# A change to a kernel

A Trainium2 kernel in raw Bass. Each change is traced through the code before it is run; then its result is given, and at the end why.

## The inputs

The reference program's inputs, by name, type and shape:

~~~text
x: float32 [4, 512, 512]
fside_BxSxS_0: float32 [4, 512, 512]
cond_512: float32 [4, 128]
L0_cond_w: float32 [512]
L0_cond_u: float32 [512]
L0_attn_Wq: float32 [512, 512]
L0_attn_Wk: float32 [512, 512]
L0_attn_Wv: float32 [512, 512]
L0_attn_Wg: float32 [512, 512]
L0_attn_Wo: float32 [512, 512]
L0_attn_gamma: float32 [512]
L0_attn_beta: float32 [512]
L0_cond2_w: float32 [512]
L0_cond2_u: float32 [512]
L0_ffn_gate_weight: float32 [16, 512]
L0_ffn_e_score_correction_bias: float32 [16]
L0_ffn_gate_proj: float32 [16, 352, 512]
L0_ffn_up_proj: float32 [16, 352, 512]
L0_ffn_down_proj: float32 [16, 512, 352]
L0_ffn_shared_gate_w: float32 [704, 512]
L0_ffn_shared_up_w: float32 [704, 512]
L0_ffn_shared_down_w: float32 [512, 704]
L1_cond_w: float32 [512]
L1_cond_u: float32 [512]
L1_attn_W_in: float32 [2192, 512]
L1_attn_W_theta: float32 [32, 512]
L1_attn_W_lambda: float32 [16, 512]
L1_attn_W_out: float32 [512, 1024]
L1_attn_B_bias: float32 [1, 64]
L1_attn_C_bias: float32 [1, 64]
L1_attn_A_log: float32 [16]
L1_attn_D_param: float32 [16]
L1_attn_dt_bias: float32 [16]
L1_cond2_w: float32 [512]
L1_cond2_u: float32 [512]
L1_ffn_gate_w: float32 [2048, 512]
L1_ffn_up_w: float32 [2048, 512]
L1_ffn_down_w: float32 [512, 2048]
~~~

## The kernel

This version passes the check below. Parts that the changes do not touch are left out, as marked.

~~~python
from contextlib import ExitStack
import concourse.bass as bass
from concourse import mybir
import numpy as np
F32 = mybir.dt.float32
F32R = mybir.dt.float32r
BF16 = mybir.dt.bfloat16
U32 = mybir.dt.uint32
ALU = mybir.AluOpType
ACT = mybir.ActivationFunctionType
AX = mybir.AxisListType
P = 128
NB, T, D = 4, 512, 512
NC = D // P
NT = T // P
LAYERS = 4
GH, GK = 16, 32
HPC = P // GK
NE, EI, NSH = 16, 352, 2
ST = -(-NSH * EI // P)
MT = ST + NE * EI // P
GUW, DW = 2 * NC * P, D
WSLOTS = 4
SH, SP_, SN = 16, 64, 64
DI = SH * SP_
FI = 2048
FB = FI // 512
QB = 32
MAGIC = 12582912.0
TWO_PI = (6.28125, float(np.float32(2 * np.pi - 6.28125)),
          2 * np.pi - 6.28125 - float(np.float32(2 * np.pi - 6.28125)))
class Event:
    def __init__(self, sem, per, unit=1, before=0):
        self.sem, self.per, self.unit, self.before = sem, per, unit, before
    def at(self, b, k):
        return (b * self.per + k + self.before) * self.unit
def constant_table():
# ... lines 38 to 62 left out
    parts["low16"] = np.tile(np.tril(np.ones((NE, NE)), -1).reshape(1, -1), (P, 1))
    parts["low4"] = np.tile(np.tril(np.ones((4, 4)), -1).reshape(1, -1), (P, 1))
    parts["eps"] = np.tile(np.array([[1e-5, 1.1920929e-07, 1.0, 0.0]]), (P, 1))
    at, n = {}, 0
    for k, v in parts.items():
        at[k] = (n, v.shape[1])
        n += v.shape[1]
    return at, np.concatenate(list(parts.values()), 1).astype(np.float32)
def value_selectors():
    selv = np.zeros((P, GK, HPC, GK), np.float32)
    for h in range(HPC):
        for v in range(GK):
            selv[h * GK + v, v, h, :] = 1.0
    return selv.reshape(P, -1)
def expert_rows():
    sel = np.zeros((3, NE, NE * EI), np.float32)
    for e in range(NE):
        sel[:, e, e * EI:(e + 1) * EI] = 1.0
    return sel.reshape(3 * NE, -1)
def build(nc, A, out, scratch_fq, scratch_mx):
    cat, ctab = constant_table()
    ctx = ExitStack()
    with ctx:
        def sb(name, cols, parts=P):
            return ctx.enter_context(nc.sbuf_tensor("sb_" + name, [parts, cols], F32))
        def ev(name, per, unit=1, before=0):
            return Event(ctx.enter_context(nc.semaphore(name)), per, unit, before)
        banks = [ctx.enter_context(nc.psum_tensor(f"bank{i}", [P, 512], F32)) for i in range(8)]
        def bank(i, rows=P):
            return banks[i][0:rows, :]
        passed = ctx.enter_context(nc.semaphore("passed"))
        def hold(eng):
            eng.sem_inc(passed, 1)
        const = sb("const", ctab.shape[1])
        def cst(name, rows=P):
            a, n = cat[name]
            return const[0:rows, a:a + n]
        eps_ln, eps_rms, one = (const[:, cat["eps"][0] + i:cat["eps"][0] + i + 1] for i in range(3))
        xT = sb("xT", NC * T)
        hT = sb("hT", NC * T)
        R = [sb(f"ratio{i}", NC * T) for i in range(LAYERS)]
        small = sb("small", 1024)
        pos = [0]
        def carve(n, parts=P):
            pos[0] += n
            return small[0:parts, pos[0] - n:pos[0]]
        wu = carve(LAYERS * 2 * NC)
        wu4 = wu.rearrange("p (l a c) -> p l a c", l=LAYERS, a=2)
        condT = carve(NB)
        tf = carve(NB)
        dscale = carve(NB)
        oscale = carve(NB + 1)
        dec0 = carve(LAYERS * NC)
        decay = carve((NB + 1) * LAYERS * NC)
        decay_b = carve(2 * LAYERS * NC)
        osc_b = carve(2)
        comb = carve(NT * NE)
# ... lines 120 to 132 left out
        WCOLS = 17408
        work = sb("work", WCOLS)
        def w(a, n, parts=P):
            assert a + n <= WCOLS, (a, n)
            return work[0:parts, a:a + n]
        RCOLS = 12288
        parts = ctx.enter_context(nc.sbuf_tensor("sb_parts", [P, RCOLS], F32R))
        selv_r = ctx.enter_context(nc.sbuf_tensor("sb_selv_r", [P, GK * P], F32R))
# ... lines 141 to 144 left out
        x_copied = ev("x_copied", 1)
        stored = ev("stored", 1, 16, 1)
        setup_pe = ev("setup_pe", 0)
        setup_act = ev("setup_act", 0)
        setup_dve = ev("setup_dve", 0)
        ld_f = [ev(f"ld_f{i}", 4, 16, 2) for i in range(2)]
        r_min = ev("r_min", 8, 1, 4)
        r_exp = ev("r_exp", 8, 1, 4)
        r_min2 = ev("r_min2", 8, 1, 4)
        r_exp2 = ev("r_exp2", 8, 1, 4)
        r_done = ev("r_done", 8, 1, 4)
        sig_ready = ev("sig_ready", LAYERS * NC)
        h_ready = ev("h_ready", LAYERS)
        x_ready = ev("x_ready", LAYERS * NC)
        prep_ld = [ev(f"prep_ld{i}", 0, 16) for i in range(4)]
        prep_v = ev("prep_v", 0)
        prep_q = ev("prep_q", 0)
        prep_t = ev("prep_t", 0)
        prep_c = ev("prep_c", 0)
        prep_st = [ev(f"prep_st{i}", 0, 16) for i in range(2)]
        ld_gw = ev("ld_gw", NC, 16)
        g_proj = ev("g_proj", NC)
        g_evac = ev("g_evac", NC)
        g_vlo = ev("g_vlo", NC)
        NS = NC * GK
# ... lines 170 to 173 left out
        NG = GK // 4
# ... lines 175 to 205 left out
        ld_sw = ev("ld_sw", 4, 16)
        ld_so = ev("ld_so", 2, 16)
        s_proj = ev("s_proj", 1)
        s_sq = ev("s_sq", 1)
# ... lines 210 to 240 left out
        s_st = ev("s_st", NT - 1)
        s_state = ev("s_state", NT - 1)
        s_gx = ev("s_gx", NT)
        s_dx = ev("s_dx", NT)
        s_xdec = ev("s_xdec", NT - 1)
        s_sdec = ev("s_sdec", NT - 1)
        s_y = ev("s_y", NT)
        s_yss = ev("s_yss", NT)
        s_yr = ev("s_yr", NT)
        s_yn = ev("s_yn", NT)
        s_tr = ev("s_tr", NT)
        s_ynT = ev("s_ynT", NT)
        s_out = ev("s_out", 1)
        ld_fw = [ev(f"ld_fw{s}", 2, 16) for s in range(2)]
        f_tx = ev("f_tx", NT)
        f_qx = ev("f_qx", NT)
        f_tq = ev("f_tq", NT)
        f_xT = ev("f_xT", NT)
        f_gate = ev("f_gate", NT * FB)
        f_mul = ev("f_mul", NT * FB)
        f_gu = ev("f_gu", NT * FB)
        f_silu = ev("f_silu", NT * FB)
        f_q = ev("f_q", NT * FB)
        f_tr = ev("f_tr", NT * FB)
        f_hT = ev("f_hT", NT * FB)
# ... lines 266 to 268 left out
        NSB, NPB = 3, 6
# ... lines 270 to 286 left out
        def split_slots(at, n):
            return [[parts[:, at + (2 * s + i) * n:at + (2 * s + i + 1) * n] for i in range(2)] for s in range(2)]
        guw = split_slots(0, GUW)
        dnw = split_slots(4096, DW)
# ... lines 291 to 294 left out
        fch = [w(13824 + s * T, T) for s in range(2)]
        def ch(ap, c):
            return ap[:, c * T:(c + 1) * T]
        block = ctx.enter_context(nc.Block())
        NIN, NQV = 4, 3
# ... lines 300 to 305 left out
        NFQ, NMX = 26, 48
        NPREP = NFQ + NMX
        wzx = big[:, 0:8192].rearrange("p (m c o) -> p m c o", m=4, c=NC)
        wout = big[:, 8192:12288].rearrange("p (m c o) -> p m c o", m=2, c=4)
        wm6 = w(14912, 1024).rearrange("p (c o) -> p c o", c=NC)
        ynT = w(0, 8 * T)
        ynT8 = ynT.rearrange("p (i t) -> p i t", i=8)
        xh = [w(4096 + k * 1024, 1024) for k in range(NT)]
        o = 8192
        Xd = w(o, 1024)
        Md = w(o + 1024, 1024).rearrange("p (s n) -> p s n", s=2)
        Xg = [w(o + 2048, 1024), w(14272, 1024)]
        Yt = [w(o + 3072, 1024), w(15296, 1024)]
        state = w(o + 4096, 1024, SN)
        tm = w(13312, NT * 3 * SH).rearrange("p (k a h) -> p k a h", k=NT, a=3)
        Btm = w(13504, NT * SN).rearrange("p (k n) -> p k n", k=NT)
        Gm = w(13760, NT * P).rearrange("p (k n) -> p k n", k=NT)
        Dx = w(16320, 1024)
# ... lines 324 to 350 left out
        def r3(ap, n):
            return ap.rearrange("p (a n) -> p a n", n=n)
        def store_prepared(sp, i):
            s = i % 2
            sp.wait_ge(prep_c.sem, i + 1)
            src = r3(pt_[s], P)
            if i < NFQ:
                dst = scratch_fq[i // 4][:, :, (i % 4) * P:(i % 4 + 1) * P]
            else:
                k = i - NFQ
                dst = scratch_mx[k // 12][(k // 4) % 3][:, :, (k % 4) * P:(k % 4 + 1) * P]
            sp.dma_start(dst, src).then_inc(prep_st[s].sem, 16)
        def load_f(sp, n, f_row):
            sp.dma_start(fch[n % 2], f_row[n % NC]).then_inc(ld_f[n % 2].sem, 16)
        f_next = A["fT"][1:NB + 1]
        x_next = A["xT"][1:NB + 1]
        @block.sync
        def _(sp):
            sp.sem_inc(stored.sem, 16)
            for dst, src in ((const[:, :], A["consts"]), (condT, A["condT"]),
                             (wu, A["wu"]), (gb, A["gb"]), (gwT, A["gwT"]),
                             (gate_bias, A["gate_bias"].rearrange("(a n) -> a n", a=1).to_broadcast([P, NE])),
                             (bcb, A["bc_bias"]), (alog, A["A_log"].rearrange("(a n) -> a n", n=1)),
                             (dtb, A["dt_bias"].rearrange("(a n) -> a n", n=1)),
                             (Dbc, A["D_param"].rearrange("(a n) -> a n", a=1).to_broadcast([P, SH]))):
                sp.dma_start(dst, src).then_inc(ld_const.sem, 16)
            load_f(sp, 4, A["fT"][0])
            load_f(sp, 5, A["fT"][0])
            for i in range(NPREP):
                s = i % NIN
                if i >= NIN:
                    sp.wait_ge(prep_q.sem, i - NIN + 1)
                sp.dma_start(pin[s], A["w_fq"][i] if i < NFQ else A["w_mx"][i - NFQ]).then_inc(prep_ld[s].sem, 16)
                if i >= 3:
                    store_prepared(sp, i - 3)
# ... lines 386 to 395 left out
            sp.dma_start(gw, A["w_qkvg"][0]).then_inc(ld_gw.sem, 16)
            sp.dma_start(r3(xnext, T), A["xT"][0]).then_inc(ld_x.sem, 16)
            with sp.Fori(0, NB) as b:
                sp.wait_ge(h_ready.sem, h_ready.at(b, 1))
                sp.dma_start(wo, A["wo"]).then_inc(ld_wo.sem, 16)
                for c in range(1, NC):
# ... lines 402 to 404 left out
                for j in range(MT):
# ... lines 406 to 419 left out
                    if j % 6 == 5 and 2 <= n < 8:
                        sp.wait_ge(r_done.sem, r_done.at(b, n - 1))
                        load_f(sp, n, A["fT"][b] if n < NC else f_next[b])
                sp.wait_ge(m_down.sem, m_down.at(b, MT))
                for m in (2, 3, 0, 1):
                    sp.dma_start(wzx[:, m, :, :], scratch_fq[m]).then_inc(ld_sw.sem, 16)
                for m in range(2):
                    sp.dma_start(wout[:, m, :, :], scratch_fq[4 + m]).then_inc(ld_so.sem, 16)
                for ib in range(FB):
                    s = ib % 2
                    if ib == 0:
                        sp.wait_ge(s_xz.sem, s_xz.at(b, NT * 4))
                    elif ib == 1:
                        sp.wait_ge(s_out.sem, s_out.at(b, 1))
                    else:
                        sp.wait_ge(f_down.sem, f_down.at(b, ib - 1))
                    sp.dma_start(fw[s], scratch_mx[ib].rearrange("m p c o -> p m c o")).then_inc(ld_fw[s].sem, 16)
                sp.dma_start(r3(xnext, T), x_next[b]).then_inc(ld_x.sem, 16)
                sp.wait_ge(f_gu.sem, f_gu.at(b, NT * FB))
                sp.dma_start(gw, A["w_qkvg"][0]).then_inc(ld_gw.sem, 16)
                sp.wait_ge(x_ready.sem, x_ready.at(b, LAYERS * NC))
                sp.dma_start(out[b], r3(xT[:, :], T)).then_inc(stored.sem, 16)
            sp.wait_ge(stored.sem, 16 * (NB + 1))
            sp.wait_ge(ld_x.sem, 16 * (NB + 1))
            sp.wait_ge(ld_gw.sem, 16 * (NB * NC + 1))
        @block.tensor
        def _(pe):
# ... lines 447 to 456 left out
            with pe.Fori(0, NB) as b:
                def project(m, k):
                    return pe.matmul(bank(m), gw[:, m, k, :], ch(hT, k), start=(k == 0), stop=(k == NC - 1))
                def chunk(c):
                    u = b * NC + c
# ... lines 462 to 486 left out
                def reduce_group(c, g):
                    u = b * NC + c
                    pe.wait_ge(g_prod.sem, u * GK + 4 * g + 5)
                    if g == 0:
                        pe.wait_ge(y_evac.sem, u + 1)
                        hold(pe)
                    red = cst("red")[:, (7 - g) * HPC:(15 - g) * HPC]
                    for j in range(4):
                        mm = pe.matmul(bank(4)[32 * j:32 * j + 32, :], red, Pb[(c * GK + 4 * g + j) % NPB],
                                       start=(g == 0), stop=(g == NG - 1))
                    mm.then_inc(g_red.sem, 1)
                pe.wait_ge(h_ready.sem, h_ready.at(b, 1))
                hold(pe)
                pe.wait_ge(ld_gw.sem, ld_gw.at(b, 1))
# ... lines 501 to 507 left out
                for k in range(NC):
                    mm = pe.matmul(bank(0), cst("avg_d"), ch(yT, k), start=(k == 0), stop=(k == NC - 1))
                mm.then_inc(ln_mean.sem, 1)
                pe.wait_ge(ln_sq.sem, ln_sq.at(b, 1))
# ... lines 512 to 520 left out
                mm.then_inc(o_done.sem, 1)
                pe.wait_ge(h_ready.sem, h_ready.at(b, 2))
                for t in range(NT):
                    for k in range(NC):
# ... lines 525 to 528 left out
                def three(dst, lhs, rhs, first, last):
                    pe.matmul(dst, lhs[0], rhs[0], start=first, stop=False)
                    pe.matmul(dst, lhs[0], rhs[1], start=False, stop=False)
                    return pe.matmul(dst, lhs[1], rhs[0], start=False, stop=last)
                def project_in(j, which, dst):
                    for k in range(NC):
                        a = (which * NC + k) * P
                        mm = three(dst, [x[:, a:a + P] for x in guw[j % 2]], [ch(x, k) for x in hsp],
                                   k == 0, k == NC - 1)
                    return mm
                def down(j):
                    pe.wait_ge(m_dlo.sem, m_dlo.at(b, j + 1))
                    pe.wait_ge(m_inter.sem, m_inter.at(b, j + 1))
                    for oc in range(NC):
                        mm = three(bank(oc), [x[:, oc * P:(oc + 1) * P] for x in dnw[j % 2]], isp[j % 2],
                                   j == 0, j == MT - 1)
                    mm.then_inc(m_down.sem, 1)
# ... lines 546 to 566 left out
                down(MT - 1)
                pe.wait_ge(h_ready.sem, h_ready.at(b, 3))
                pe.wait_ge(ld_sm.sem, ld_sm.at(b, 1))
                for i, (a, n) in enumerate(((0, 64), (64, 64), (128, 128))):
                    for k in range(NC):
                        mm = pe.matmul(bank(i, n), wm6[:, k, a:a + n], ch(hT, k), start=(k == 0), stop=(k == NC - 1))
                mm.then_inc(s_proj.sem, 1)
                pe.wait_ge(ld_sw.sem, ld_sw.at(b, 4))
                idn = cst("ident")
                for i in range(NT * 4):
# ... lines 577 to 608 left out
                    for kk in range(NC):
                        mm = pe.matmul(bank(6 + i % 2), ch(hT, kk)[:, k * P:(k + 1) * P], wzx[:, m, kk, :],
                                       start=(kk == 0), stop=(kk == NC - 1))
                    mm.then_inc(s_xz.sem, 1)
                pe.wait_ge(s_silu.sem, s_silu.at(b, NT * 4))
                pe.wait_ge(s_gm.sem, s_gm.at(b, 1))
                def cs_bcast(k, g):
                    for hh in range(4):
                        h = g * 4 + hh
                        mm = pe.matmul(bank(5 + g % 2)[:, hh * P:(hh + 1) * P], cst("selh", SH)[:, h * P:(h + 1) * P],
                                       cst_[:, k * P:(k + 1) * P], start=True, stop=True)
                    mm.then_inc(s_csb.sem, 1)
                def diagonal(k, g):
                    pe.wait_ge(s_m.sem, s_m.at(b, k * 4 + g + 1))
                    for hh in range(4):
                        h = g * 4 + hh
                        mm = pe.matmul(bank(h // 8)[:, (h % 8) * SP_:(h % 8 + 1) * SP_],
                                       Md[:, g % 2, hh * P:(hh + 1) * P],
                                       Xg[k % 2][:, h * SP_:(h + 1) * SP_], start=True, stop=True)
                    mm.then_inc((s_yd if g == 3 else s_mu).sem, 1)
                def y_transposes(k):
                    pe.wait_ge(s_yn.sem, s_yn.at(b, k + 1))
                    for i in range(8):
                        mm = pe.transpose(bank(2 + i // 4)[:, (i % 4) * P:(i % 4 + 1) * P],
                                          Yt[k % 2][:, i * P:(i + 1) * P], idn)
                    mm.then_inc(s_tr.sem, 1)
                for k in range(NT):
                    t = slice(k * P, (k + 1) * P)
                    if k:
                        pe.wait_ge(s_y.sem, s_y.at(b, k))
                    for h in range(2):
                        col = slice(h * 512, (h + 1) * 512)
                        mm = pe.matmul(bank(h), cst("shift"), xh[k][:, col], start=True, stop=(k == 0))
                        if k:
                            mm = pe.matmul(bank(h), cst("edge"), xh[k - 1][:, col], start=False, stop=True)
                    mm.then_inc(s_shift.sem, 1)
                    cs_bcast(k, 0)
                    cs_bcast(k, 1)
                    pe.wait_ge(s_diff.sem, s_diff.at(b, k * 4 + 1))
                    cs_bcast(k, 2)
                    pe.wait_ge(s_xg.sem, s_xg.at(b, k + 1))
                    diagonal(k, 0)
                    pe.wait_ge(s_diff.sem, s_diff.at(b, k * 4 + 2))
                    cs_bcast(k, 3)
                    diagonal(k, 1)
                    if k:
                        y_transposes(k - 1)
                    if k:
                        pe.wait_ge(s_ynT.sem, s_ynT.at(b, k))
                        pe.wait_ge(s_state.sem, s_state.at(b, k))
                    else:
                        pe.wait_ge(s_tmc.sem, s_tmc.at(b, 1))
                    for h in range(2):
                        mm = pe.matmul(bank(2 + h), BCn[:, 1, t], state[:, h * 512:(h + 1) * 512],
                                       start=True, stop=True)
                    mm.then_inc(s_yo.sem, 1)
                    diagonal(k, 2)
                    diagonal(k, 3)
                    if k < NT - 1:
                        pe.wait_ge(s_xdec.sem, s_xdec.at(b, k + 1))
                        for h in range(2):
                            mm = pe.matmul(bank(4 + 3 * h, SN), Btm[:, k, :], Xd[:, h * 512:(h + 1) * 512],
                                           start=True, stop=True)
                        mm.then_inc(s_st.sem, 1)
                pe.wait_ge(s_y.sem, s_y.at(b, NT))
                y_transposes(NT - 1)
                pe.wait_ge(ld_so.sem, ld_so.at(b, 2))
                pe.wait_ge(s_ynT.sem, s_ynT.at(b, NT))
                for oc in range(NC):
                    for i in range(8):
                        mm = pe.matmul(bank(oc), wout[:, i // 4, i % 4, oc * P:(oc + 1) * P], ch(ynT, i),
                                       start=(i == 0), stop=(i == 7))
                mm.then_inc(s_out.sem, 1)
                pe.wait_ge(h_ready.sem, h_ready.at(b, 4))
                def x_transpose(t):
                    if t:
                        pe.wait_ge(f_qx.sem, f_qx.at(b, t))
                    for c in range(NC):
                        mm = pe.transpose(bank(7)[:, c * P:(c + 1) * P], ch(hT, c)[:, t * P:(t + 1) * P], idn)
                    mm.then_inc(f_tx.sem, 1)
                def xq_transpose(t):
                    pe.wait_ge(f_qx.sem, f_qx.at(b, t + 1))
                    if t == 1:
                        pe.wait_ge(f_xT.sem, f_xT.at(b, 1))
                    elif t > 1:
                        pe.wait_ge(f_hT.sem, f_hT.at(b, t - 1))
                    for c in range(NC):
                        mm = pe.transpose(bank(6)[:, c * P:(c + 1) * P], fqx[t % 2][:, c * P:(c + 1) * P], idn)
                    mm.then_inc(f_tq.sem, 1)
                x_transpose(0)
                xq_transpose(0)
                x_transpose(1)
                def f_transposes(i):
                    pe.wait_ge(f_q.sem, f_q.at(b, i + 1))
                    if i < NT - 1:
                        pe.wait_ge(f_xT.sem, f_xT.at(b, i + 2))
                    else:
                        pe.wait_ge(f_hT.sem, f_hT.at(b, i))
                    for c in range(4):
                        mm = pe.transpose(bank(6)[:, c * P:(c + 1) * P], fq[i % 2][:, c * P:(c + 1) * P], idn)
                    mm.then_inc(f_tr.sem, 1)
                def f_downs(ib):
                    pe.wait_ge(f_hT.sem, f_hT.at(b, (ib + 1) * NT))
                    for oc in range(NC):
                        for i in range(4):
                            mm = pe.matmul(bank(oc), fw[ib % 2][:, 2, i, oc * P:(oc + 1) * P], hqT[ib % 2][:, i, :],
                                           start=(ib == 0 and i == 0), stop=(ib == FB - 1 and i == 3))
                    mm.then_inc(f_down.sem, 1)
# ... lines 717 to 744 left out
        def ratio_exps(act, b, n, second):
            if second:
                act.wait_ge(r_min2.sem, r_min2.at(b, n + 1))
                act.activation(eup[:, T:2 * T], fmin_u, ACT.Exp).then_inc(r_exp2.sem, 1)
            else:
                act.wait_ge(r_min.sem, r_min.at(b, n + 1))
                act.activation(ekp[:, T:2 * T], fmin_e, ACT.Exp)
                act.activation(eup[:, T:2 * T], fmin_u, ACT.Exp).then_inc(r_exp.sem, 1)
        @block.scalar
        def _(act):
            act.sem_inc(y_evac.sem, 1)
            act.wait_ge(setup_pe.sem, 1)
            act.activation(tf, bank(0)[:, 0:NB], ACT.Sigmoid)
            act.wait_ge(ld_const.sem, 16 * 10)
            act.activation(dec0.rearrange("p (l c) -> p l c", l=LAYERS), wu4[:, :, 0, :], ACT.Exp)
            act.activation(negA, alog, ACT.Exp)
            act.drain()
# ... lines 762 to 777 left out
            with act.Fori(0, NB) as b:
                def sigmoids(i, src):
                    for c in range(NC):
                        if i:
                            act.wait_ge(x_ready.sem, x_ready.at(b, (i - 1) * NC + c + 1))
                        act.activation(ch(hT, c), ch(src, c), ACT.Sigmoid).then_inc(sig_ready.sem, 1)
                act.wait_ge(ld_x.sem, ld_x.at(b, 0))
                sigmoids(0, xnext)
                act.wait_ge(stored.sem, stored.at(b, 0))
                act.activation(xT[:, :], xnext, ACT.Copy).then_inc(x_copied.sem, 1)
                def evacuate(c):
                    s = c % 2
                    act.wait_ge(g_proj.sem, g_proj.at(b, c + 1))
                    if c >= 2:
                        act.wait_ge(g_prod.sem, g_prod.at(b, (c - 1) * GK))
                    act.activation(vhi[s], bank(2), ACT.Copy)
                    act.activation(ag[s], bank(3), ACT.Sigmoid)
                    act.activation(kg[s], bank(1), ACT.Copy)
                    act.activation(qg[s], bank(0), ACT.Copy, scale=float(GK) ** -0.5).then_inc(g_evac.sem, 1)
                evacuate(0)
                for c in range(NC):
                    if c + 1 < NC:
                        evacuate(c + 1)
                    act.wait_ge(g_red.sem, g_red.at(b, (c + 1) * NG))
                    act.activation(ch(yT, c), bank(4), ACT.Copy).then_inc(y_evac.sem, 1)
                act.wait_ge(ln_cent.sem, ln_cent.at(b, 1))
                act.activation(ysq, yT, ACT.Square).then_inc(ln_sq.sem, 1)
# ... lines 805 to 807 left out
                def gu_hi(j):
                    act.wait_ge(ld_mw[j % WSLOTS].sem, ld_mw[j % WSLOTS].at(b, j // WSLOTS + 1))
                    if j >= 2:
                        act.wait_ge(m_up.sem, m_up.at(b, j - 1))
                    i = j - ST
                    if i >= 0:
                        act.wait_ge(ld_ms[i % WSLOTS].sem, ld_ms[i % WSLOTS].at(b, i // WSLOTS + 1))
                        act.activation(mselb[i % 2], msel[i % WSLOTS], ACT.Copy)
                    act.activation(guw[j % 2][0], mraw[j % WSLOTS][:, 0:GUW], ACT.Copy).then_inc(m_guhi.sem, 1)
                gu_hi(0)
                act.wait_ge(h_ready.sem, h_ready.at(b, 2))
                act.activation(hsp[0], hT[:, :], ACT.Copy).then_inc(m_hhi.sem, 1)
                act.wait_ge(m_logit.sem, m_logit.at(b, 1))
                act.activation(comb, bank(7)[:, 0:NT * NE], ACT.Sigmoid).then_inc(m_score.sem, 1)
                for j in range(MT):
                    act.wait_ge(m_gate.sem, m_gate.at(b, j + 1))
# ... lines 824 to 840 left out
                    act.activation(isp[j % 2][0], inter, ACT.Copy).then_inc(m_ihi.sem, 1)
                sigmoids(2, xT)
                act.wait_ge(s_proj.sem, s_proj.at(b, 1))
                act.activation(vt, bank(2)[64:64 + SH, :], ACT.Copy).then_inc(s_raw.sem, 1)
# ... lines 845 to 847 left out
                act.activation(th, bank(2, SN), ACT.Copy)
                act.activation(lamt, bank(2)[96:96 + SH, :], ACT.Sigmoid).then_inc(s_th.sem, 1)
                act.wait_ge(s_v.sem, s_v.at(b, 1))
                act.activation(nab, nab, ACT.Exp)
                act.drain()
                act.activation(nab, nab, ACT.Ln, bias=one[0:SH, :]).then_inc(s_ln.sem, 1)
                for i in range(NT * 4):
# ... lines 855 to 871 left out
                    if i % 4 < 2:
                        q = act.activation(xh[k][:, h * 512:(h + 1) * 512], bank(6 + h), ACT.Silu)
                    else:
                        q = act.activation(ynT8[:, 4 * h:4 * h + 4, k * P:(k + 1) * P], r3(bank(6 + h), P), ACT.Silu)
                    q.then_inc(s_silu.sem, 1)
                def decay_exp(k, g):
                    act.wait_ge(s_diff.sem, s_diff.at(b, k * 4 + g + 1))
                    act.activation(Md[:, g % 2, :], Md[:, g % 2, :], ACT.Exp).then_inc(s_exp.sem, 1)
                def normalise(k):
                    act.wait_ge(s_yr.sem, s_yr.at(b, k + 1))
                    act.activation(Yt[k % 2], Yt[k % 2], ACT.Copy, scale=ss[:, 2:3]).then_inc(s_yn.sem, 1)
                def y_evacuate(k):
                    act.wait_ge(s_tr.sem, s_tr.at(b, k + 1))
                    for i in range(2):
                        q = act.activation(ynT8[:, 4 * i:4 * i + 4, k * P:(k + 1) * P], r3(bank(2 + i), P), ACT.Copy)
                    q.then_inc(s_ynT.sem, 1)
                for k in range(NT):
                    decay_exp(k, 0)
                    if k:
                        normalise(k - 1)
                    decay_exp(k, 1)
                    decay_exp(k, 2)
                    if k:
                        y_evacuate(k - 1)
                    decay_exp(k, 3)
                    act.wait_ge(s_y.sem, s_y.at(b, k + 1))
                    act.activation(Dx, Yt[k % 2], ACT.Square, accum_out=ss[:, 0:1])
                    act.drain()
                    act.activation(ss[:, 1:2], ss[:, 0:1], ACT.Sqrt, bias=eps_rms, scale=1.0 / DI).then_inc(s_yss.sem, 1)
                normalise(NT - 1)
                y_evacuate(NT - 1)
                sigmoids(3, xT)
                for i in range(FB * NT + 1):
                    if i < NT:
                        act.wait_ge(f_tq.sem, f_tq.at(b, i + 1))
                        act.activation(xqT[:, :, i * P:(i + 1) * P], r3(bank(6), P), ACT.Copy).then_inc(f_xT.sem, 1)
                    if i < FB * NT:
                        act.wait_ge(f_gate.sem, f_gate.at(b, i + 1))
                        if i >= 2:
                            act.wait_ge(f_mul.sem, f_mul.at(b, i - 1))
                        act.activation(fs[i % 2], bank(4), ACT.Silu).then_inc(f_silu.sem, 1)
                    if i:
                        ib, t = (i - 1) // NT, (i - 1) % NT
                        act.wait_ge(f_tr.sem, f_tr.at(b, i))
# ... lines 916 to 920 left out
        def _(pool):
            pool.sem_inc(g_prod.sem, 1)
            for i in range(NPREP):
                s, v, src = i % 2, pv[i % NQV], pin[i % NIN]
                pool.wait_ge(prep_v.sem, i + 1)
                if i >= NFQ:
                    pool.tensor_tensor(v, v, pm[i % NQV], ALU.add)
                    pool.drain()
                    pool.tensor_tensor(v, v, pm[i % NQV], ALU.subtract)
                else:
                    f3 = pamx[i % NQV][:, 4:8].unsqueeze(2).to_broadcast([P, 4, P])
                    pool.tensor_tensor(r3(v, P), r3(v, P), f3, ALU.mult)
# ... lines 933 to 937 left out
                if i >= NFQ:
                    sc = pamx[i % NQV][:, 16:32].unsqueeze(2).to_broadcast([P, 16, QB])
                    pool.tensor_tensor(r3(pq[s], QB), r3(v, QB), sc, ALU.mult).then_inc(prep_q.sem, 1)
                else:
                    pool.tensor_tensor(pq[s], v, src, ALU.add).then_inc(prep_q.sem, 1)
            with pool.Fori(0, NB) as b:
# ... lines 944 to 948 left out
                def low(dst, src, hi):
                    return pool.tensor_tensor(dst, src, hi.bitcast(F32), ALU.subtract)
                def gu_lo(j):
                    pool.wait_ge(m_guhi.sem, m_guhi.at(b, j + 1))
                    low(guw[j % 2][1], mraw[j % WSLOTS][:, 0:GUW], guw[j % 2][0]).then_inc(m_gulo.sem, 1)
                gu_lo(0)
                pool.wait_ge(m_hhi.sem, m_hhi.at(b, 1))
                low(hsp[1], hT[:, :], hsp[0]).then_inc(m_hlo.sem, 1)
                for j in range(MT):
                    if j + 1 < MT:
# ... lines 959 to 961 left out
                def per_head(dst, src, factor):
                    rows = dst.shape[0]
                    f3 = factor.unsqueeze(2).to_broadcast([rows, SH, SP_])
                    return pool.tensor_tensor(r3(dst, SP_), r3(src, SP_), f3, ALU.mult)
                pool.wait_ge(s_tmc.sem, s_tmc.at(b, 1))
                pool.wait_ge(s_silu.sem, s_silu.at(b, NT * 4))
                per_head(Xg[0], xh[0], tm[:, 0, 0, :]).then_inc(s_gx.sem, 1)
                for k in range(NT):
# ... lines 970 to 973 left out
                    if k < NT - 1:
                        pool.wait_ge(s_xg.sem, s_xg.at(b, k + 1))
                        per_head(Xd, Xg[k % 2], dend[:, hs]).then_inc(s_xdec.sem, 1)
                        per_head(Xg[(k + 1) % 2], xh[k + 1], tm[:, k + 1, 0, :]).then_inc(s_gx.sem, 1)
                        pool.wait_ge(s_yo.sem, s_yo.at(b, k + 1))
                        per_head(state, state, eL[0:SN, hs]).then_inc(s_sdec.sem, 1)
        @block.vector
        def _(dve):
            tt, ts, stt = dve.tensor_tensor, dve.tensor_scalar, dve.scalar_tensor_tensor
            def bcast(ap, n):
                return ap.unsqueeze(2).to_broadcast([ap.shape[0], ap.shape[1], n])
# ... lines 985 to 997 left out
            def quantise(dst, src, v, m, amx):
                nbk = 512 // QB
                quantise_head(src, v, m, amx)
                dve.drain()
                tt(v, v, m, ALU.add)
                dve.drain()
                tt(v, v, m, ALU.subtract)
                dve.drain()
                return tt(r3(dst, QB), r3(v, QB), bcast(amx[:, nbk:2 * nbk], QB), ALU.mult)
# ... lines 1007 to 1018 left out
            LC = LAYERS * NC
# ... lines 1020 to 1022 left out
            def ratio_start(b, n):
                g0, c = (2, n) if 0 <= n < NC else (0, n % NC)
                f = fch[n % 2]
                dve.wait_ge(ld_f[n % 2].sem, ld_f[n % 2].at(b, n // 2 + 1))
                ts(fmin_e, f, 30.0, None, ALU.min)
                ts(fmin_u, f, wu4[:, g0, 1, c:c + 1], 30.0, ALU.add, ALU.min).then_inc(r_min.sem, 1)
# ... lines 1029 to 1094 left out
            with dve.Fori(0, NB) as b:
                def gate(i):
                    for c in range(NC):
                        dve.wait_ge(sig_ready.sem, sig_ready.at(b, i * NC + c + 1))
                        q = tt(ch(hT, c), ch(hT, c), ch(R[i], c), ALU.mult)
                    q.then_inc(h_ready.sem, 1)
                def residual(i):
                    for oc in range(NC):
                        tt(ch(xT, oc), ch(xT, oc), bank(oc), ALU.add).then_inc(x_ready.sem, 1)
                    dve.drain()
                gate(0)
                def v_low(c):
                    dve.wait_ge(g_evac.sem, g_evac.at(b, c + 1))
                    tt(vlo[c % 2], bank(2), vhi[c % 2].bitcast(F32), ALU.subtract).then_inc(g_vlo.sem, 1)
# ... lines 1109 to 1212 left out
                dve.wait_ge(m_down.sem, m_down.at(b, MT))
                residual(1)
                gate(2)
                dve.wait_ge(s_raw.sem, s_raw.at(b, 1))
                ts(vt, vt, dtb, None, ALU.add)
# ... lines 1218 to 1275 left out
                dve.wait_ge(s_tm.sem, s_tm.at(b, 1))
                dve.tensor_copy(tm[:, :, :, :], bank(2)[:, 0:NT * 3 * SH].rearrange("p (k a h) -> p k a h", k=NT, a=3))
                dve.tensor_copy(Btm[:, :, :], bank(3)[:, 0:NT * SN].rearrange("p (k n) -> p k n", k=NT))
                dve.tensor_copy(csl, bank(4)[:, 0:NT * SH])
                dve.memset(state[:, :], 0.0)
                dve.drain()
                tt(r3(dend, SH), r3(csl, SH), tm[:, :, 2, :], ALU.subtract).then_inc(s_tmc.sem, 1)
                dve.drain()
                dve.wait_ge(s_cb.sem, s_cb.at(b, 1))
                tt(Gm[:, :, :], r3(bank(5), P), cst("tri").unsqueeze(1).to_broadcast([P, NT, P]), ALU.mult)\
                    .then_inc(s_gm.sem, 1)
                dve.wait_ge(s_exps.sem, s_exps.at(b, 1))
                for k in range(NT):
                    def differences(g):
                        dve.wait_ge(s_csb.sem, s_csb.at(b, k * 4 + g + 1))
                        if g >= 2:
                            dve.wait_ge(s_mu.sem, s_mu.at(b, k * 3 + g - 1))
                        tt(r3(Md[:, g % 2, :], P), r3(bank(5 + g % 2), P),
                           bcast(tm[:, k, 2, g * 4:(g + 1) * 4], P), ALU.subtract).then_inc(s_diff.sem, 1)
                    def masked(g):
                        dve.wait_ge(s_exp.sem, s_exp.at(b, k * 4 + g + 1))
                        m3 = r3(Md[:, g % 2, :], P)
                        stt(out=m3, in0=m3, scalar=10000.0, in1=Gm[:, k, :].unsqueeze(1).to_broadcast([P, 4, P]),
                            op0=ALU.min, op1=ALU.mult).then_inc(s_m.sem, 1)
                        dve.drain()
# ... lines 1301 to 1306 left out
                    for h in range(2):
                        tt(r3(Xd[:, h * 512:(h + 1) * 512], SP_), r3(bank(h), SP_),
                           bcast(tm[:, k, 1, h * 8:(h + 1) * 8], SP_), ALU.mult)
                    dve.drain()
                    dve.wait_ge(s_gx.sem, s_gx.at(b, k + 1))
                    tt(x, x, Xd, ALU.add).then_inc(s_xg.sem, 1)
                    differences(1)
                    masked(0)
                    differences(2)
                    masked(1)
                    differences(3)
                    masked(2)
                    masked(3)
                    y = Yt[k % 2]
                    dve.wait_ge(s_yo.sem, s_yo.at(b, k + 1))
                    for h in range(2):
                        tt(r3(y[:, h * 512:(h + 1) * 512], SP_), r3(bank(2 + h), SP_),
                           bcast(ecs[:, k * SH + h * 8:k * SH + h * 8 + 8], SP_), ALU.mult)
                    dve.drain()
                    dve.wait_ge(s_dx.sem, s_dx.at(b, k + 1))
                    tt(y, y, Dx, ALU.add)
                    dve.drain()
                    dve.wait_ge(s_yd.sem, s_yd.at(b, k + 1))
                    for h in range(2):
                        yh = y[:, h * 512:(h + 1) * 512]
                        tt(yh, yh, bank(h), ALU.add)
                    dve.drain()
                    tt(r3(y, P), r3(y, P), ynT8[:, :, k * P:(k + 1) * P], ALU.mult).then_inc(s_y.sem, 1)
                    if k < NT - 1:
                        dve.wait_ge(s_sdec.sem, s_sdec.at(b, k + 1))
                        dve.wait_ge(s_st.sem, s_st.at(b, k + 1))
                        for h in range(2):
                            st = state[:, h * 512:(h + 1) * 512]
                            q = tt(st, st, bank(4 + 3 * h, SN), ALU.add)
                        q.then_inc(s_state.sem, 1)
                dve.wait_ge(s_yss.sem, s_yss.at(b, NT))
                dve.reciprocal(ss[:, 2:3], ss[:, 1:2]).then_inc(s_yr.sem, 1)
                dve.wait_ge(s_out.sem, s_out.at(b, 1))
                residual(2)
                gate(3)
                def quantise_x(t):
                    dve.wait_ge(f_tx.sem, f_tx.at(b, t + 1))
                    if t >= 2:
                        dve.wait_ge(f_tq.sem, f_tq.at(b, t - 1))
                    quantise(fqx[t % 2], bank(7), fv, fm, famx).then_inc(f_qx.sem, 1)
                    dve.drain()
                quantise_x(0)
                quantise_x(1)
                for i in range(FB * NT):
                    dve.wait_ge(f_silu.sem, f_silu.at(b, i + 1))
                    dve.wait_ge(f_gu.sem, f_gu.at(b, i + 1))
                    tt(fh, fs[i % 2], bank(5), ALU.mult).then_inc(f_mul.sem, 1)
# ... lines 1359 to 1365 left out
                dve.wait_ge(f_down.sem, f_down.at(b, FB))
                residual(3)
def host_arrays(i):
    ct = np.ascontiguousarray
    def channel_major(x):
        return ct(x.transpose(0, 2, 1).reshape(NB, NC, P, T).transpose(0, 2, 1, 3))
    def per_channel(v):
        return v.reshape(NC, P).T
    def k_major(wt):
        o, k = wt.shape
        return wt.T.reshape(k // P, P, o).transpose(1, 0, 2)
    r = {}
    r["consts"] = constant_table()[1]
    r["moe_sel"] = expert_rows()
    rows = np.arange(NB + 1) % NB
    r["xT"] = ct(channel_major(i["x"])[rows])
    r["fT"] = ct(channel_major(i["fside_BxSxS_0"])[rows].transpose(0, 2, 1, 3))
    r["selv"] = value_selectors()
# ... lines 1384 to 1386 left out
    def by_value(v):
        return v.reshape(NC, HPC, GK // 4, 4, *v.shape[1:]).swapaxes(1, 3).reshape(v.shape)
    r["gb"] = ct(np.concatenate([per_channel(by_value(i["L0_attn_gamma"])),
                                 per_channel(by_value(i["L0_attn_beta"]))], 1))
# ... lines 1391 to 1397 left out
    pad = np.zeros((ST * P - NSH * EI, D), np.float32)
    gate = np.concatenate([i["L0_ffn_shared_gate_w"], pad, i["L0_ffn_gate_proj"].reshape(NE * EI, D)])
    up = np.concatenate([i["L0_ffn_shared_up_w"], pad, i["L0_ffn_up_proj"].reshape(NE * EI, D)])
    down = np.concatenate([i["L0_ffn_shared_down_w"].T, pad,
                           i["L0_ffn_down_proj"].transpose(0, 2, 1).reshape(NE * EI, D)])
    gu = np.stack([k_major(gate), k_major(up)], 1).reshape(P, 2, NC, MT, P)
    r["moe_w"] = ct(np.concatenate([gu.transpose(3, 0, 1, 2, 4).reshape(MT, P, GUW), down.reshape(MT, P, D)], 2))
    win, th, lam, wout = (i[f"L1_attn_{n}"] for n in ("W_in", "W_theta", "W_lambda", "W_out"))
    dtw = win[2 * DI + 2 * SN:]
    r["w_fq"] = ct(np.concatenate([win[:2 * DI], wout.reshape(D, 2, 512).transpose(1, 0, 2).reshape(2 * D, 512),
                                   win[2 * DI:2 * DI + 2 * SN], th, th, dtw, lam, lam, dtw]).reshape(-1, P, 512))
    g, u, d = i["L1_ffn_gate_w"], i["L1_ffn_up_w"], i["L1_ffn_down_w"]
    mx = np.stack([g.reshape(FB, 512, D), u.reshape(FB, 512, D), d.reshape(D, FB, 512).transpose(1, 0, 2)], 1)
    r["w_mx"] = ct(mx.reshape(-1, P, 512))
    return r
def kernel(**inputs):
    import concourse.bacc as _bacc
    from concourse.bass_utils import run_bass_kernel_spmd as _run
    nc = _bacc.Bacc("TRN2", target_bir_lowering=False, num_devices=1)
    arrays = host_arrays({k: np.asarray(v) for k, v in inputs.items()})
    A = {k: nc.dram_tensor(k, list(v.shape), F32, kind="ExternalInput").ap() for k, v in arrays.items()}
    out = nc.dram_tensor("out", [NB, P, NC, T], F32, kind="ExternalOutput").ap()
    fq = nc.dram_tensor("scratch_fq", [7, P, 4, 512], F32, kind="Internal").ap()
    mx = nc.dram_tensor("scratch_mx", [FB, 3, P, 4, 512], F32, kind="Internal").ap()
    build(nc, A, out, fq, mx)
    got = _run(nc, [arrays], core_ids=[0]).results[0]["out"]
    return np.ascontiguousarray(got.transpose(0, 2, 1, 3).reshape(NB, D, T).transpose(0, 2, 1))
~~~

## The check

Each version is built for the chip and then run in the instruction-level simulator with its race detector on. The run must end, and the outputs must be finite and agree with the reference within bounds. A version can fail by a data race, a semaphore race, a deadlock, NaN or inf, wrong values, a read of memory that it has not written, or a refusal by the build. The simulator fills memory that was never written with NaN and refuses most reads of bytes that still belong to an earlier tile.

## Change 1, to the kernel above

~~~diff
--- before.py
+++ after.py
@@ -154,7 +154,7 @@
         r_exp2 = ev("r_exp2", 8, 1, 4)
         r_done = ev("r_done", 8, 1, 4)
         sig_ready = ev("sig_ready", LAYERS * NC)
-        h_ready = ev("h_ready", LAYERS)
+        h_ready = ev("h_ready", LAYERS - 1)
         x_ready = ev("x_ready", LAYERS * NC)
         prep_ld = [ev(f"prep_ld{i}", 0, 16) for i in range(4)]
         prep_v = ev("prep_v", 0)
@@ -250,7 +250,8 @@
         s_yn = ev("s_yn", NT)
         s_tr = ev("s_tr", NT)
         s_ynT = ev("s_ynT", NT)
-        s_out = ev("s_out", 1)
+        s_out = ev("s_out", NT)
+        h_tile = ev("h_tile", NT)
         ld_fw = [ev(f"ld_fw{s}", 2, 16) for s in range(2)]
         f_tx = ev("f_tx", NT)
         f_qx = ev("f_qx", NT)
@@ -362,6 +363,8 @@
             sp.dma_start(dst, src).then_inc(prep_st[s].sem, 16)
         def load_f(sp, n, f_row):
             sp.dma_start(fch[n % 2], f_row[n % NC]).then_inc(ld_f[n % 2].sem, 16)
+        def tile_of(x, k):
+            return x[:, :].rearrange("p (c t) -> p c t", c=NC)[:, :, k * P:(k + 1) * P]
         f_next = A["fT"][1:NB + 1]
         x_next = A["xT"][1:NB + 1]
         @block.sync
@@ -430,7 +433,7 @@
                     if ib == 0:
                         sp.wait_ge(s_xz.sem, s_xz.at(b, NT * 4))
                     elif ib == 1:
-                        sp.wait_ge(s_out.sem, s_out.at(b, 1))
+                        sp.wait_ge(s_out.sem, s_out.at(b, NT))
                     else:
                         sp.wait_ge(f_down.sem, f_down.at(b, ib - 1))
                     sp.dma_start(fw[s], scratch_mx[ib].rearrange("m p c o -> p m c o")).then_inc(ld_fw[s].sem, 16)
@@ -632,6 +635,16 @@
                         mm = pe.transpose(bank(2 + i // 4)[:, (i % 4) * P:(i % 4 + 1) * P],
                                           Yt[k % 2][:, i * P:(i + 1) * P], idn)
                     mm.then_inc(s_tr.sem, 1)
+                def out_project(k):
+                    if k == 0:
+                        pe.wait_ge(ld_so.sem, ld_so.at(b, 2))
+                    else:
+                        pe.wait_ge(x_ready.sem, x_ready.at(b, 2 * NC + k))
+                    for oc in range(NC):
+                        for i in range(8):
+                            mm = pe.matmul(bank(7)[:, oc * P:(oc + 1) * P], wout[:, i // 4, i % 4, oc * P:(oc + 1) * P],
+                                           ynT8[:, i, k * P:(k + 1) * P], start=(i == 0), stop=(i == 7))
+                    mm.then_inc(s_out.sem, 1)
                 for k in range(NT):
                     t = slice(k * P, (k + 1) * P)
                     if k:
@@ -642,6 +655,8 @@
                         if k:
                             mm = pe.matmul(bank(h), cst("edge"), xh[k - 1][:, col], start=False, stop=True)
                     mm.then_inc(s_shift.sem, 1)
+                    if k:
+                        pe.wait_ge(s_state.sem, s_state.at(b, k))
                     cs_bcast(k, 0)
                     cs_bcast(k, 1)
                     pe.wait_ge(s_diff.sem, s_diff.at(b, k * 4 + 1))
@@ -653,34 +668,30 @@
                     diagonal(k, 1)
                     if k:
                         y_transposes(k - 1)
+                    diagonal(k, 2)
                     if k:
                         pe.wait_ge(s_ynT.sem, s_ynT.at(b, k))
-                        pe.wait_ge(s_state.sem, s_state.at(b, k))
                     else:
                         pe.wait_ge(s_tmc.sem, s_tmc.at(b, 1))
                     for h in range(2):
                         mm = pe.matmul(bank(2 + h), BCn[:, 1, t], state[:, h * 512:(h + 1) * 512],
                                        start=True, stop=True)
                     mm.then_inc(s_yo.sem, 1)
-                    diagonal(k, 2)
                     diagonal(k, 3)
                     if k < NT - 1:
                         pe.wait_ge(s_xdec.sem, s_xdec.at(b, k + 1))
                         for h in range(2):
-                            mm = pe.matmul(bank(4 + 3 * h, SN), Btm[:, k, :], Xd[:, h * 512:(h + 1) * 512],
+                            mm = pe.matmul(bank(4 + h, SN), Btm[:, k, :], Xd[:, h * 512:(h + 1) * 512],
                                            start=True, stop=True)
                         mm.then_inc(s_st.sem, 1)
+                    if k:
+                        out_project(k - 1)
                 pe.wait_ge(s_y.sem, s_y.at(b, NT))
                 y_transposes(NT - 1)
-                pe.wait_ge(ld_so.sem, ld_so.at(b, 2))
                 pe.wait_ge(s_ynT.sem, s_ynT.at(b, NT))
-                for oc in range(NC):
-                    for i in range(8):
-                        mm = pe.matmul(bank(oc), wout[:, i // 4, i % 4, oc * P:(oc + 1) * P], ch(ynT, i),
-                                       start=(i == 0), stop=(i == 7))
-                mm.then_inc(s_out.sem, 1)
-                pe.wait_ge(h_ready.sem, h_ready.at(b, 4))
+                out_project(NT - 1)
                 def x_transpose(t):
+                    pe.wait_ge(h_tile.sem, h_tile.at(b, t + 1))
                     if t:
                         pe.wait_ge(f_qx.sem, f_qx.at(b, t))
                     for c in range(NC):
@@ -695,6 +706,7 @@
                     for c in range(NC):
                         mm = pe.transpose(bank(6)[:, c * P:(c + 1) * P], fqx[t % 2][:, c * P:(c + 1) * P], idn)
                     mm.then_inc(f_tq.sem, 1)
+                pe.wait_ge(x_ready.sem, x_ready.at(b, 2 * NC + NT))
                 x_transpose(0)
                 xq_transpose(0)
                 x_transpose(1)
@@ -891,16 +903,18 @@
                         normalise(k - 1)
                     decay_exp(k, 1)
                     decay_exp(k, 2)
+                    decay_exp(k, 3)
                     if k:
                         y_evacuate(k - 1)
-                    decay_exp(k, 3)
                     act.wait_ge(s_y.sem, s_y.at(b, k + 1))
                     act.activation(Dx, Yt[k % 2], ACT.Square, accum_out=ss[:, 0:1])
                     act.drain()
                     act.activation(ss[:, 1:2], ss[:, 0:1], ACT.Sqrt, bias=eps_rms, scale=1.0 / DI).then_inc(s_yss.sem, 1)
                 normalise(NT - 1)
                 y_evacuate(NT - 1)
-                sigmoids(3, xT)
+                for k in range(NT):
+                    act.wait_ge(x_ready.sem, x_ready.at(b, 2 * NC + k + 1))
+                    act.activation(tile_of(hT, k), tile_of(xT, k), ACT.Sigmoid).then_inc(sig_ready.sem, 1)
                 for i in range(FB * NT + 1):
                     if i < NT:
                         act.wait_ge(f_tq.sem, f_tq.at(b, i + 1))
@@ -1285,6 +1299,9 @@
                 tt(Gm[:, :, :], r3(bank(5), P), cst("tri").unsqueeze(1).to_broadcast([P, NT, P]), ALU.mult)\
                     .then_inc(s_gm.sem, 1)
                 dve.wait_ge(s_exps.sem, s_exps.at(b, 1))
+                def residual_tile(k):
+                    dve.wait_ge(s_out.sem, s_out.at(b, k + 1))
+                    tt(tile_of(xT, k), tile_of(xT, k), r3(bank(7), P), ALU.add).then_inc(x_ready.sem, 1)
                 for k in range(NT):
                     def differences(g):
                         dve.wait_ge(s_csb.sem, s_csb.at(b, k * 4 + g + 1))
@@ -1317,6 +1334,8 @@
                     differences(3)
                     masked(2)
                     masked(3)
+                    if k >= 2:
+                        residual_tile(k - 2)
                     y = Yt[k % 2]
                     dve.wait_ge(s_yo.sem, s_yo.at(b, k + 1))
                     for h in range(2):
@@ -1337,13 +1356,17 @@
                         dve.wait_ge(s_st.sem, s_st.at(b, k + 1))
                         for h in range(2):
                             st = state[:, h * 512:(h + 1) * 512]
-                            q = tt(st, st, bank(4 + 3 * h, SN), ALU.add)
+                            q = tt(st, st, bank(4 + h, SN), ALU.add)
                         q.then_inc(s_state.sem, 1)
                 dve.wait_ge(s_yss.sem, s_yss.at(b, NT))
                 dve.reciprocal(ss[:, 2:3], ss[:, 1:2]).then_inc(s_yr.sem, 1)
-                dve.wait_ge(s_out.sem, s_out.at(b, 1))
-                residual(2)
-                gate(3)
+                residual_tile(NT - 2)
+                for k in range(NT):
+                    if k == NT - 1:
+                        residual_tile(k)
+                    dve.wait_ge(sig_ready.sem, sig_ready.at(b, 3 * NC + k + 1))
+                    tt(tile_of(hT, k), tile_of(hT, k), tile_of(R[3], k), ALU.mult).then_inc(h_tile.sem, 1)
+                dve.drain()
                 def quantise_x(t):
                     dve.wait_ge(f_tx.sem, f_tx.at(b, t + 1))
                     if t >= 2:
~~~

### Trace

1. The hunks in diff order.
- `h_ready` goes from 4 to 3 increments per batch.
- `s_out` goes from 1 to `NT` = 4; `h_tile` (4) is new.
- `tile_of` gives a [P, 4, 128] view of an SBUF tensor.
- The sync wait before the `fw[1]` load becomes `s_out.at(b, NT)`.
- `out_project(k)` writes bank 7 from `wout` and `ynT8`.
- The PE wait on `s_state` moves ahead of `cs_bcast(k, 0)`.
- `diagonal(k, 2)` moves ahead of the bank 2/3 state product.
- The new-state product moves from banks 4 and 7 to 4 and 5.
- The four-bank output projection and `h_ready.at(b, 4)` go.
- `x_transpose` waits on `h_tile`; an `x_ready` wait precedes it.
- ACT swaps `decay_exp(k, 3)` and `y_evacuate(k-1)`, and takes the sigmoid by token tile.
- DVE gains `residual_tile`, reads banks 4 and 5, and gates by tile.

2. `h_ready`. `gate(0)`, `gate(1)` and `gate(2)` give three increments per batch, since `gate(3)` is gone. `at(b,1)` is 3b+1, and `at(b,3)` is 3b+3. Printed waits use indices 1 to 3 only, so the constant matches.

3. `x_ready` and `sig_ready`. Residuals 0 and 1 give x_ready 1 to 8, the tiles 9 to 12, residual 3 gives 13 to 16. Tile k's completion is 2*4+k+1, which is the ACT wait. Sigmoids 0 to 2 give 12 counts and the tiles 13 to 16; DVE waits for `3 * NC + k + 1`, 13 to 16. Each has one incrementing engine. The counts agree.

4. Layout of `out_project`. The stationary operand is a [128,128] slice of `wout`, the moving operand is `ynT8[:, i, k*P:(k+1)*P]`, [128,128], and the result is output block oc at columns oc*128. `r3(bank(7), P)` has shape [128,4,128], matching `tile_of(xT, k)` with c = oc. Are the four groups in one bank harmful, since each `start` clears the bank's bits? Group oc runs i = 0 to 7 to its end before group oc+1 starts. The Trainium skill's PSUM page says that `first_mm` clears bits and not data, so finished columns stay. 512 fp32 fill exactly one bank.

5. Is bank 7 free for `out_project(0)`? It runs in PE trip k=1. The last earlier user is the xz product in `bank(6 + i % 2)`, read by ACT; PE waits `s_silu.at(b, NT * 4)` before the scan. The old user at `bank(4 + 3 * h)` is now `bank(4 + h)`. For k=1, 2, 3 the wait is x_ready 9, 10, 11, the completion of residual tile 0, 1, 2. Before `x_transpose(0)` the wait is 12. Every reuse of bank 7 is ordered.

6. Who writes the operands? `ynT8` tile k-1 is written by `y_evacuate(k-1)`, counted by `s_ynT` k, and PE waits for `s_ynT.at(b, k)` earlier in the same trip. The last tile waits for `s_ynT.at(b, NT)`. `wout` is covered by `ld_so.at(b, 2)` at k=0; the removed wait is replaced there. Sync's load of `fw[1]` now waits for all four `s_out`, so a `wout` overlap is ordered.

7. Does the new state product in bank 5 collide with `cs_bcast`? Bank 5 holds g=0 and g=2, read by `differences(0)` and `differences(2)`. The product follows `diagonal(k, 3)`, which waits for `s_m` 4k+4. That comes after `differences(2)` on DVE, and through `s_exp`, for which ACT waited on `s_diff`. In the next trip `cs_bcast(k+1, 0)` rewrites bank 5, but `pe.wait_ge(s_state.sem, s_state.at(b, k))` now stands before it, and `s_state` follows both DVE reads. The `Gm` read of bank 5 is covered by `s_gm`. Bank 4's `csl` read precedes `s_tmc`, waited at k=0. Closed.

8. Bank 6: `cs_bcast(k+1, 1)` follows `differences(3)` of trip k, covered by `s_m` 4k+4. `diagonal(k, 2)` writes bank 1 after `s_xg`, so the DVE shift reads are over; DVE reads it next after `s_yd`.

9. Can the earlier `s_state` wait deadlock? At PE trip 1 it needs count 1: DVE at the end of trip 0 needs `s_sdec` 1 and `s_st` 1. Pool's decay needs `s_yo` 1; PE issued both in trip 0. At trip 3 it needs 3, given by trips 0 to 2. No cycle.

10. Can `diagonal(k, 2)` before the `s_yo` product deadlock? It needs `masked(2)`, which follows `differences(3)` on DVE. That needs `s_csb` 4k+4 and `s_mu` 3k+2, both issued by PE before `y_transposes(k-1)`. `masked(2)` needs ACT's third exp, before `y_evacuate`. ACT's fourth exp also needs only `differences(3)`. `y_evacuate(k-1)` needs `s_tr` k, which PE posts after `normalise(k-1)`. The s_yr lines for inner trips are left out, but the diff leaves that chain alone. No cycle in the printed lines.

11. `residual_tile` order. DVE trip 2 waits for `s_out` 1 (PE trip 1). PE trip 2 then waits for x_ready 9 before `out_project(1)`; `masked(3)` precedes the residual, so `diagonal(2, 3)` is not blocked. DVE trip 3 takes `s_out` 2, and PE trip 3 waits for 10. After the loop DVE sends the last `s_yr` first, then takes `s_out` 3; PE's final projection waits for 11. DVE gates tiles 0 to 2 from ACT, whose needs are 9 to 11, then takes `s_out` 4. ACT reaches the sigmoids after `y_evacuate(3)`, which needs only `s_yn` and `s_tr` 4. All advance.

12. Data races on xT and hT. DVE may write xT tile 2 while ACT reads tile 1: columns c*512+256.. against c*512+128.., disjoint. The removed drain after `residual(2)` guarded no read now present: xT is next read by DVE in `residual(3)`, after a `dve.drain()`. ACT rewrites hT only after the silu evacuations, hence after the xz matmuls that read hT. PE reads hT tile t after `h_tile` t+1, other engines touching only other tiles. `R[3]` was formed before; its `ratio_step` lines are left out, and the new read falls no earlier than the end of the scan.

13. Banks in the FFN, now that `h_ready.at(b, 4)` is gone. Banks 0 and 1 were last read before `s_y` 4; banks 2 and 3 by ACT before `s_ynT` 4; bank 4 before `s_state` 3; bank 5 by `differences(2)`, bank 6 by `differences(3)`. PE has waited for each. FFN buffers in `work` are first written after `f_tx`, which follows the last projection on PE; MATMULs complete in program order by the Trainium skill's TensorE page, so the `ynT` reads are over.

14. ACT's swap: `y_evacuate(k-1)` writes tile k-1 of `ynT8`, while DVE reads tile k only after `s_yo`, behind `s_ynT`. `Md` and banks 2/3 are disjoint. Operand legality: ACT and DVE operands are three-dimensional fp32, with at most one PSUM input each.

15. Forecast: no fault is found. The riskiest access is the state product in bank 5, next to `cs_bcast`; the moved `s_state` wait closes it, together with `s_m` 4k+4. Residual doubt lies in left-out lines using `h_ready` or `s_out`. The version should pass.

Verdict before the run: it passes the check (chance of passing: 88 in 100).

### Result

The version passed the check.

## Why change 1 passed

A near version failed with a data race:

~~~text
PsumBankConflict: PSUM bank conflict (core 0): DVE READ(bank7) and the earlier PE WRITE(bank7) both use PSUM bank 7, partitions 0-31, and nothing orders them: the earlier instruction is PE instruction #3055 and engine DVE is only synchronized with PE instructions through #3051.
Prior Instruction I-4878 :  PE Matmult out=[dt.float32@bank7_set+384:[[512, 128], [1, 128]]] in=[dt.float32@sb_const_set:[[3344, 128], [1, 128]], dt.float32@sb_hT_set+1536:[[2048, 128], [1, 128]]] start_tensor_calc=True stop_tensor_calc=True is_transpose=True tile_size=(128, 128) tile_position=(0, 0)  update:S[f_tx]++1
[cut]
~~~

From that version to this one:

~~~diff
--- before.py
+++ after.py
@@ -707,4 +707,5 @@
                         mm = pe.transpose(bank(6)[:, c * P:(c + 1) * P], fqx[t % 2][:, c * P:(c + 1) * P], idn)
                     mm.then_inc(f_tq.sem, 1)
+                pe.wait_ge(x_ready.sem, x_ready.at(b, 2 * NC + NT))
                 x_transpose(0)
                 xq_transpose(0)
~~~

The tightest place is the handover of bank 7 from the output projection to the feed-forward transposes.

DVE gates tiles 0, 1 and 2 before `if k == NT - 1: residual_tile(k)`. The first `h_tile` increment therefore comes before DVE reads the last projection out of bank 7. `x_transpose(0)` needs only that first increment, and it writes the same bank.

The line that keeps this right is `pe.wait_ge(x_ready.sem, x_ready.at(b, 2 * NC + NT))`. It waits for count 12 in batch 0, which is posted when the last `residual_tile` completes.

The near version lacks exactly this wait. Its message names a PE transpose into `bank7_set+384` from `sb_hT_set+1536`, updating `f_tx`. The offset 1536 is 3 * 512 + 0, so this is block 3 of token tile 0, the last transpose of `x_transpose(0)`. The printed part of the message does not name the DVE reader. It is likely `residual_tile(NT - 1)`, because `quantise_x(0)` first waits for `f_tx`. DVE is synchronized only through #3051, four instructions before #3055, which fits the end of `out_project(NT - 1)` followed by four transposes.

The rule is in the message and in the Trainium skill's PSUM page: two engines on one bank and quadrant must be ordered.

On a chip. No chip run of this version is shown, and a pass in the simulator leaves that open.

The trace in hindsight. Step 5 decided it: "Before `x_transpose(0)` the wait is 12". That is 2 * 4 + 4, the last tile's residual. It did not spell out that `h_tile` 1 comes before that read, and step 15 ranked bank 5 as riskier; the near run shows bank 7 exposed once the wait is missing.



Step 10 touches the left-out `s_yr` lines, step 12 the left-out `ratio_step` code, and step 13 rests partly on the left-out layout of the feed-forward buffers. The pass settles, for the simulator, the doubts over deadlock and over left-out uses of `h_ready` and `s_out`.

To carry over. When a whole-tensor wait is replaced by per-tile waits, check that the first tile's semaphore also covers the last tile's read of any PSUM bank that the next stage overwrites. If it does not, find the separate wait that covers that read.
